# A change to a kernel

A Trainium2 kernel in Tile for eight cores. Each change is traced through the code before it is run; then its result is given, and at the end why.

## The inputs

From the reference program:

~~~python
kernel_name = 'mk_xattn_seq_d1_seqx_r4_64a91f'
~~~

The reference program's inputs, by name, type and shape, before any split over the cores:

~~~text
x: bfloat16 [16, 112, 320]
ctx_2048: bfloat16 [16, 375, 512]
fside_S_0: bfloat16 [112]
L0_xattn_W_q: bfloat16 [320, 320]
L0_xattn_W_k: bfloat16 [512, 320]
L0_xattn_W_v: bfloat16 [512, 320]
L0_xattn_W_k_ip: bfloat16 [512, 320]
L0_xattn_W_v_ip: bfloat16 [512, 320]
L0_xattn_W_out: bfloat16 [320, 320]
L0_xattn_b_out: bfloat16 [320]
~~~

## The kernel

This version passes the check below.

~~~python
from contextlib import ExitStack
from concourse import mybir
from concourse.bass import ds
from concourse.bass_primitives import MemoryType
from concourse.libnrt import (
    PhysicalAddress,
    get_dma_mask_from_physical,
    logical_to_physical_core_id,
)
F32 = mybir.dt.float32
BF = mybir.dt.bfloat16
ACT = mybir.ActivationFunctionType
ALU = mybir.AluOpType
AX = mybir.AxisListType
ET = mybir.EngineType
S, C, E, H, DH, T, NIP = 112, 320, 512, 20, 16, 371, 4
TB = 124
NT = (124, 124, 123)
VW_ = 21
CH = 4
CW = CH * S
CS = (128, 128, 64)
LSC = 2.0 ** 20
ZLO, ZHI = 2.0 ** -12, 2.0 ** 24
HC = C // 2
GROUPS = [list(range(8))]
def input_shard_spec():
    b8 = ("core_a", "core_b", "hbm")
    return {"x": (b8, None, None), "ctx_2048": (b8, None, None)}
def kernel(tc, ins, outs):
    nc = tc.nc
    x, ctx, fside = ins["x"], ins["ctx_2048"], ins["fside_S_0"]
    W = {k: ins["L0_xattn_" + k] for k in ("W_q", "W_k", "W_v", "W_k_ip", "W_v_ip", "W_out", "b_out")}
    out = outs[0]
    PE, V, A, G, SP = nc.tensor, nc.vector, nc.scalar, nc.gpsimd, nc.sync
    with ExitStack() as st:
        sb = st.enter_context(tc.sbuf_pool(name="sb", bufs=1))
        ps_s = st.enter_context(tc.psum_pool(name="ps_s", bufs=2))
        ps_y = st.enter_context(tc.psum_pool(name="ps_y", bufs=4))
        def t(shape, dt, name):
            return sb.tile(shape, dt, name=name)
        def bank(kind, shape, dt=F32):
            return {"s": ps_s, "y": ps_y}[kind].tile(shape, dt, name=kind)
        cx = [t([TB, 3, E], BF, f"cx{b}") for b in range(2)]
        ip_sb = t([8, E], BF, "ip_sb")
        wk = t([128, 4, C], BF, "wk")
        wv = t([128, 4, C + 8], BF, "wv")
        wki = t([128, 4, C], BF, "wki")
        wvi = t([128, 4, C], BF, "wvi")
        wq = t([128, 3, C], BF, "wq")
        wo = t([128, 3, C], BF, "wo")
        x_sb = t([S, 2, C], BF, "x_sb")
        fs_b = t([S, 1], BF, "fs_b")
        fs = t([S, 1], F32, "fs")
        wz = t([128, 512], BF, "wz")
        ident = t([128, 128], BF, "ident")
        m8 = t([128, 8], F32, "m8")
        m2 = t([128, 2], F32, "m2")
        sel = t([128, CH, CH], BF, "sel")
        NPT, NPR = 4, 3
        PT = [t([TB, 3, CW + 16], BF, f"PT{i}") for i in range(NPT)]
        PR = [t([TB, 3, CW + 16], BF, f"PR{i}") for i in range(NPR)]
        kT = [t([128, 3, 3 * TB + 4], BF, f"kT{b}") for b in range(2)]
        qb = [t([128, 3, 2, S], BF, f"qb{b}") for b in range(2)]
        va = [t([TB, 3, H, VW_], BF, f"va{b}") for b in range(2)]
        gat = [t([S, 7, C], BF, f"gat{b}") for b in range(2)]
        cT = [t([128, 4, 3 * TB], BF, f"cT{b}") for b in range(2)]
        U = [[t([TB, 3 * TB], BF, f"U{b}{i}") for i in range(3)] for b in range(2)]
        xT = t([128, 3, 2 * S], BF, "xT")
        qT = t([128, 3, 2 * S], BF, "qT")
        ipn = t([8, E], BF, "ipn")
        sq = t([8, E], F32, "sq")
        n2 = t([8, 1], F32, "n2")
        ipT = t([128, 4, 8], BF, "ipT")
        bdk = t([128, 3, 2, 8, 4], BF, "bdk")
        bdv = t([128, 3, 2, 8, 4], BF, "bdv")
        RW = CH * VW_ + CH
        rs = t([S, 10, RW], F32, "rs")
        w = [t([S, H], F32, f"w{b}") for b in range(2)]
        ez = [t([S, H], F32, f"ez{b}") for b in range(2)]
        rz = [t([S, H], F32, f"rz{b}") for b in range(2)]
        at = [t([S, H, DH], BF, f"at{b}") for b in range(2)]
        aT = [t([128, 3, S], BF, f"aT{b}") for b in range(2)]
        aip = t([S, 2, 80], F32, "aip")
        VWt = [t([97, C], BF, f"VW{b}") for b in range(2)]
        pbT = [t([97, S], BF, f"pbT{b}") for b in range(2)]
        zc = t([S, 10, CH], F32, "zc")
        zi = t([S, 10, CH], BF, "zi")
        zn = t([1, 10 * CH], F32, "zn")
        zs = t([1, 1], F32, "zs")
        ones = t([S, 1], BF, "ones")
        mr = t([S, CH], F32, "mr")
        pf = t([S, CH, T], BF, "pf")
        pts = t([TB, CH, 3, S], BF, "pts")
        kst = t([DH, CH, T + 1], BF, "kst")
        qst = t([DH, CH, S], BF, "qst")
        cxs = t([TB, 2, 3, E], BF, "cxs")
        vas = t([TB, 2, 3, H, VW_], BF, "vas")
        sqs = t([S, E], BF, "sqs")
        nst = t([S, CH], F32, "nst")
        pbx = t([80, S], BF, "pbx")
        nq = t([S, 10, CH], F32, "nq")
        dr = st.enter_context(tc.tile_pool(name="dr", bufs=1, space=MemoryType.DRAM))
        kd = dr.tile([2 * C, T + 1], BF, name="kd")
        qd = dr.tile([2 * C, S], BF, name="qd")
        osb = [t([S, C], BF, f"osb{b}") for b in range(2)]
        oview = out.rearrange("(r b) s c -> b s r c", b=2)
        def w512(w):
            return w[:, :].rearrange("(k p) c -> p k c", p=128)
        R = {}
        held = {}
        def setup():
            cv = [ctx[b, 0:372, :].rearrange("(p j) e -> p j e", j=3) for b in range(2)]
            A.preload_act_table_set("natural_log_exp_and_others")
            SP.dma_start(out=cx[0][:, 0, :], in_=cv[0][:, 0, :])
            SP.dma_start(out=cx[0][:, 1:3, :], in_=cv[0][:, 1:3, :])
            SP.dma_start(out=x_sb[:, 0, :], in_=x[0, :, :])
            SP.dma_start(out=wq[:, 0:2, :], in_=W["W_q"][0:256, :].rearrange("(k p) c -> p k c", p=128))
            SP.dma_start(out=wq[0:64, 2, :], in_=W["W_q"][256:320, :])
            for b in range(2):
                SP.dma_start(out=ip_sb[4 * b:4 * b + 4, :], in_=ctx[b, 371:375, :])
            SP.dma_start(out=wk[:], in_=w512(W["W_k"]))
            SP.dma_start(out=x_sb[:, 1, :], in_=x[1, :, :])
            SP.dma_start(out=wv[:, :, 0:C], in_=w512(W["W_v"]))
            SP.dma_start(out=cx[1][:], in_=cv[1])
            SP.dma_start(out=wki[:], in_=w512(W["W_k_ip"]))
            SP.dma_start(out=wvi[:], in_=w512(W["W_v_ip"]))
            SP.dma_start(out=wo[:, 0:2, :], in_=W["W_out"][0:256, :].rearrange("(k p) c -> p k c", p=128))
            SP.dma_start(out=wo[0:64, 2, :], in_=W["W_out"][256:320, :])
            V.memset(wz[:], 0.0)
            pz = bank("y", [128, 512])
            for _ in range(4):
                PE.matmul(pz[:], lhsT=wz[:, 0:128], rhs=wz[:], start=True, stop=True)
            G.memset(wq[64:128, 2, :].bitcast(F32), 0.0)
            G.memset(xT[64:128, 2, :].bitcast(F32), 0.0)
            G.memset(ident[:], 1.0)
            G.affine_select(out=ident[:], in_=ident[:], pattern=[[-1, 128]], compare_op=ALU.is_equal,
                            fill=0.0, base=0, channel_multiplier=1)
            G.memset(m8[:], DH ** -0.5)
            G.affine_select(out=m8[:], in_=m8[:], pattern=[[-16, 8]], compare_op=ALU.is_ge,
                            fill=0.0, base=0, channel_multiplier=1)
            G.affine_select(out=m8[:], in_=m8[:], pattern=[[16, 8]], compare_op=ALU.is_ge,
                            fill=0.0, base=15, channel_multiplier=-1)
            V.tensor_reduce(out=m2[:], in_=m8[:].rearrange("p (k s) -> p s k", s=2), axis=AX.X, op=ALU.add)
            G.dma_start(out=fs_b[:], in_=fside[:].unsqueeze(1))
            for b in range(2):
                G.memset(VWt[b][64:96, :].bitcast(F32), 0.0)
                G.memset(pbT[b][64:96, :].bitcast(F32), 0.0)
                G.memset(pbT[b][96:97, :], 1.0)
                G.dma_start(out=VWt[b][96:97, :], in_=W["b_out"][:].unsqueeze(0))
            for p_ in PT + PR:
                G.memset(p_[:, :, CW:CW + 16], 0.0)
            for b in range(2):
                G.memset(va[b][:, :, :, 16:17], 1.0)
                G.memset(kT[b][:, :, 3 * TB:], 0.0)
            G.memset(ones[:], 1.0)
            G.memset(sel[:], 0.0)
            G.memset(sel[:].rearrange("p a b -> p (a b)")[:, 0:CH * CH:CH + 1], 1.0)
            held["cc"] = st.enter_context(tc.collective(replica_groups=GROUPS, shared_outs=[g[:] for g in gat], sems=3))
            G.tensor_copy(out=fs[:], in_=fs_b[:])
        def ctr_half(b, pc, half, js=(0, 1, 2)):
            for j in js:
                for k in (2 * half, 2 * half + 1):
                    PE.transpose(pc[half][:, k % 2, j * TB:(j + 1) * TB], cx[b][:, j, 128 * k:128 * (k + 1)], ident[0:TB, 0:TB])
        def cev(b, pc, half, eng):
            (V.tensor_copy if eng is V else A.copy)(out=cT[b][:, 2 * half:2 * half + 2, :], in_=pc[half][:])
        def xtrans(b, kind="y"):
            bs = slice(b * S, (b + 1) * S)
            px = bank(kind, [128, 3, S], BF)
            for k in range(3):
                PE.transpose(px[0:CS[k], k, :], x_sb[:, b, 128 * k:128 * k + CS[k]], ident[0:S, 0:S])
            V.tensor_copy(out=xT[:, 0:2, bs], in_=px[:, 0:2, :])
            V.tensor_copy(out=xT[0:64, 2, bs], in_=px[0:64, 2, :])
        def qproj(b, kind="y"):
            bs = slice(b * S, (b + 1) * S)
            pq = bank(kind, [128, 3, S])
            for i in range(3):
                for k in range(3):
                    PE.matmul(pq[0:CS[i], i, :], lhsT=wq[:, k, 128 * i:128 * i + CS[i]], rhs=xT[:, k, bs],
                              start=k == 0, stop=k == 2)
            A.copy(out=qT[:, 0:2, bs], in_=pq[:, 0:2, :])
            A.copy(out=qT[0:64, 2, bs], in_=pq[0:64, 2, :])
        def qblk(b, eng, i0, i1):
            bs = slice(b * S, (b + 1) * S)
            n, m = CS[i0], i1 - i0
            eng.tensor_tensor(out=qb[b][0:n, i0:i1], in0=qT[0:n, i0:i1, bs].unsqueeze(2).broadcast_to([n, m, 2, S]),
                              in1=m2[0:n, :].unsqueeze(1).unsqueeze(3).broadcast_to([n, m, 2, S]), op=ALU.mult)
        def kproj(b, i, kind="y"):
            pk = bank(kind, [128, 420])[:, 0:3 * TB]
            for k in range(4):
                PE.matmul(pk[0:CS[i]], lhsT=wk[:, k, 128 * i:128 * i + CS[i]], rhs=cT[b][:, k, :], start=k == 0, stop=k == 3)
            A.copy(out=kT[b][0:CS[i], i, 0:3 * TB], in_=pk[0:CS[i]])
        def gram(b, i, kind="y"):
            pg = held["pg", b, i] = bank(kind, [TB, 3 * TB])
            for k in range(4):
                PE.matmul(pg[:, i * TB:], lhsT=cT[b][:, k, i * TB:(i + 1) * TB], rhs=cT[b][:, k, i * TB:], start=k == 0, stop=k == 3)
        def gevac(b, i):
            pg = held["pg", b, i]
            V.tensor_copy(out=U[b][i][:, i * TB:(i + 1) * TB], in_=pg[:, i * TB:(i + 1) * TB])
            if i < 2:
                A.mul(out=U[b][i][:, (i + 1) * TB:], in_=pg[:, (i + 1) * TB:], mul=2.0)
        def gram_(b, i):
            gram(b, i)
            gevac(b, i)
        def vproj(b, j, kind="y"):
            pv = bank(kind, [TB, C + 8])
            for k in range(4):
                PE.matmul(pv[:], lhsT=cT[b][:, k, j * TB:(j + 1) * TB], rhs=wv[:, k, :], start=k == 0, stop=k == 3)
            A.copy(out=va[b][:, j, :, 0:16], in_=pv[:, 0:C].rearrange("p (h d) -> p h d", d=16))
            V.tensor_copy(out=va[b][:, j, :, 17:21], in_=pv[:, C + 4 * b:C + 4 * b + 4].unsqueeze(1).broadcast_to([TB, H, 4]))
        def ip_sq():
            A.activation(out=sq[:], in_=ip_sb[:], func=ACT.Square, accum_out=n2[:])
        def ip_ln():
            V.tensor_scalar(out=n2[:], in0=n2[:], scalar1=1e-24, scalar2=None, op0=ALU.max)
            A.activation(out=n2[:], in_=n2[:], func=ACT.Ln, scale=LSC)
            A.activation(out=n2[:], in_=n2[:], func=ACT.Exp, scale=-0.5)
        def ip_nrm():
            V.tensor_scalar(out=ipn[:], in0=ip_sb[:], scalar1=n2[:], scalar2=0.5 * LSC, op0=ALU.mult, op1=ALU.mult)
        def ip_trans(kind="y"):
            pt = bank(kind, [128, 8, 8], BF)
            for k in range(4):
                PE.transpose(pt[:, k, :], ip_sb[:, 128 * k:128 * (k + 1)], ident[0:8, 0:8])
                PE.transpose(pt[:, 4 + k, :], ipn[:, 128 * k:128 * (k + 1)], ident[0:8, 0:8])
            V.tensor_copy(out=wv[:, :, C:C + 8], in_=pt[:, 4:8, :])
            V.tensor_copy(out=ipT[:], in_=pt[:, 0:4, :])
        def ip_kv(wt, bd, kind="y"):
            pk = bank(kind, [128, 3, 2, 4])
            for i in range(3):
                for k in range(4):
                    PE.matmul(pk[0:CS[i], i], lhsT=wt[:, k, 128 * i:128 * i + CS[i]], rhs=ipT[:, k, :], start=k == 0, stop=k == 3)
            for i in range(3):
                n, nh = CS[i], CS[i] // 16
                V.tensor_tensor(out=bd[0:n, i, :, 0:nh, :], in0=pk[0:n, i].unsqueeze(2).broadcast_to([n, 2, nh, 4]),
                                in1=m8[0:n, 0:nh].unsqueeze(1).unsqueeze(3).broadcast_to([n, 2, nh, 4]), op=ALU.mult)
        def ip_score(b, kind="y"):
            pa = bank(kind, [S, 80])
            for i in range(3):
                n, nh = CS[i], CS[i] // 16
                PE.matmul(pa[:, 32 * i:32 * i + 4 * nh], lhsT=qT[0:n, i, b * S:(b + 1) * S], rhs=bdk[0:n, i, b, 0:nh, :], start=True, stop=True)
            V.tensor_copy(out=aip[:, b, :], in_=pa[:])
        def ip_vw(b, late=False, kind="y"):
            pw = bank(kind, [80, C])
            for i in range(3):
                n, nh = CS[i], CS[i] // 16
                PE.matmul(pw[32 * i:32 * i + 4 * nh, :], lhsT=bdv[0:n, i, b, 0:nh, :], rhs=wo[0:n, i, :], start=True, stop=True)
            held["pw", b] = pw
            if not late:
                ip_vw_out(b)
        def ip_vw_out(b):
            A.mul(out=VWt[b][0:80, :], in_=held["pw", b][:], mul=DH ** 0.5)
        seq = [(b, c) for b in range(2) for c in range(5)]
        def score(ns, js):
            tiles = {n: bank("s", [128, 2, 512]) for n in ns}
            for j in js:
                o = (j - js[0]) * 2 * S
                for n in ns:
                    b, c = seq[n]
                    for p in range(2):
                        r = 64 * (c % 2) + 32 * p
                        PE.matmul(tiles[n][:, p, o:o + 2 * S], lhsT=kT[b][r:r + 32, c // 2, j * TB:j * TB + 128],
                                  rhs=qb[b][r:r + 32, c // 2, :, :], start=True, stop=True)
            for n in ns:
                for j in js:
                    o = (j - js[0]) * 2 * S
                    A.activation(out=PT[n % NPT][0:NT[j], j, 0:CW].rearrange("p (a f) -> p a f", a=2),
                                 in_=tiles[n][0:NT[j], :, o:o + 2 * S], func=ACT.Exp)
        def ymul(n, j, kind="y"):
            b, c = seq[n]
            P_, Q_ = PT[n % NPT], PR[n % NPR]
            y_ = bank(kind, [128, 512])
            for i2 in range(j + 1):
                PE.matmul(y_[0:NT[j], 0:CW], lhsT=U[b][i2][0:NT[i2], j * TB:j * TB + NT[j]],
                          rhs=P_[0:NT[i2], i2, 0:CW], start=i2 == 0, stop=i2 == j)
            V.tensor_tensor(out=Q_[0:NT[j], j, 0:CW], in0=y_[0:NT[j], 0:CW], in1=P_[0:NT[j], j, 0:CW], op=ALU.mult)
        def pv(r, n):
            b, c = seq[n]
            for hh in range(CH):
                for j in range(3):
                    PE.matmul(r[:, hh * VW_:(hh + 1) * VW_], lhsT=PT[n % NPT][0:NT[j], j, hh * S:hh * S + 128],
                              rhs=va[b][0:NT[j], j, CH * c + hh, :], start=j == 0, stop=j == 2)
        def pv_nsq(n, kind="y"):
            b, c = seq[n]
            r = bank(kind, [128, RW])
            pv(r, n)
            if 0 < n < 9:
                nsq(r[:, CH * VW_:], n - 1, (0,))
            m = RW if 0 < n < 9 else CH * VW_
            A.copy(out=rs[:, n, 0:m], in_=r[0:S, 0:m])
        def presum(n):
            Q_ = PR[n % NPR]
            G.tensor_tensor(out=Q_[:, 0, 0:CW], in0=Q_[:, 0, 0:CW], in1=Q_[:, 1, 0:CW], op=ALU.add)
            G.tensor_tensor(out=Q_[0:NT[2], 0, 0:CW], in0=Q_[0:NT[2], 0, 0:CW], in1=Q_[0:NT[2], 2, 0:CW], op=ALU.add)
        def nsq(q, n, js, first=True, last=True):
            for j in js:
                for hh in range(CH):
                    PE.matmul(q, lhsT=PR[n % NPR][0:NT[j], j, hh * S:hh * S + 128], rhs=sel[0:NT[j], hh, :],
                              start=first and j == js[0] and hh == 0, stop=last and j == js[-1] and hh == CH - 1)
        tl = [dict(fu=t([S, H, 4], F32, f"fu{b}"), mx=t([S, H], F32, f"mx{b}"), sm=t([S, H], F32, f"sm{b}"),
                   pb=t([S, H, 4], BF, f"pb{b}")) for b in range(2)]
        def rv(b, c0, c1):
            return rs[:, 5 * b + c0:5 * b + c1, 0:CH * VW_].rearrange("p c (h w) -> p c h w", w=VW_)
        def hv(x_, c0, c1):
            return x_[:, CH * c0:CH * c1].rearrange("p (c h) -> p c h", h=CH)
        def tail_ez(b, c0, c1):
            z = rv(b, c0, c1)[:, :, :, 16]
            V.scalar_tensor_tensor(out=hv(ez[b], c0, c1), in0=z, scalar=1e-24, in1=z, op0=ALU.mult, op1=ALU.mult)
        def tail_rz(b, c0, c1):
            V.reciprocal(out=hv(rz[b], c0, c1), in_=rv(b, c0, c1)[:, :, :, 16])
        def tail_a(b, c0, c1, eng):
            eng.tensor_tensor(out=at[b][:, CH * c0:CH * c1, :].rearrange("p (c h) d -> p c h d", h=CH), in0=rv(b, c0, c1)[:, :, :, 0:16],
                              in1=hv(rz[b], c0, c1).unsqueeze(3).broadcast_to([S, c1 - c0, CH, DH]), op=ALU.mult)
        def tail_w(b, c0, c1, src=None):
            if src is None:
                src = rs[:, 5 * b + c0 + 1:5 * b + c1 + 1, CH * VW_:]
            V.tensor_tensor(out=hv(w[b], c0, c1), in0=src, in1=hv(ez[b], c0, c1), op=ALU.max)
        def tail_ln(b):
            A.activation(out=w[b][:], in_=w[b][:], func=ACT.Ln, scale=LSC)
            A.activation(out=w[b][:], in_=w[b][:], func=ACT.Exp, scale=-0.5)
        def tail_at(b, i0, i1, kind="y"):
            pa = bank(kind, [128, 3, S], BF)
            for i in range(i0, i1):
                PE.transpose(pa[0:CS[i], i, :], at[b][:, 8 * i:8 * i + CS[i] // 16, :], ident[0:S, 0:S])
            if i0 == 0:
                A.copy(out=aT[b][:, 0:2, :], in_=pa[:, 0:2, :])
            if i1 == 3:
                A.copy(out=aT[b][0:64, 2, :], in_=pa[0:64, 2, :])
        def tail_c1(b):
            d = tl[b]
            fu = d["fu"]
            V.tensor_tensor(out=fu[:].rearrange("p (c h) n -> p c h n", h=CH), in0=rv(b, 0, 5)[:, :, :, 17:21],
                            in1=hv(w[b], 0, 5).unsqueeze(3).broadcast_to([S, 5, CH, 4]), op=ALU.mult)
        def tail_c2(b):
            fu = tl[b]["fu"]
            V.tensor_tensor(out=fu[:], in0=fu[:], in1=aip[:, b, :].rearrange("p (h n) -> p h n", n=4), op=ALU.add)
        def tail_c3(b):
            d = tl[b]
            mx = d["mx"]
            V.tensor_reduce(out=mx[:], in_=d["fu"][:], axis=AX.X, op=ALU.max)
        def tail_c4(b):
            d = tl[b]
            fu = d["fu"]
            V.tensor_tensor(out=fu[:], in0=fu[:], in1=d["mx"][:].unsqueeze(2).broadcast_to([S, H, 4]), op=ALU.subtract)
        def tail_ex(b):
            fu = tl[b]["fu"]
            A.activation(out=fu[:], in_=fu[:], func=ACT.Exp)
        def tail_d1(b):
            d = tl[b]
            sm = d["sm"]
            V.tensor_reduce(out=sm[:], in_=d["fu"][:], axis=AX.X, op=ALU.add)
        def tail_d2(b):
            sm = tl[b]["sm"]
            V.reciprocal(out=sm[:], in_=sm[:])
        def tail_d3g(b):
            d = tl[b]
            G.tensor_scalar(out=d["sm"][:], in0=d["sm"][:], scalar1=fs[:], scalar2=None, op0=ALU.mult)
            G.tensor_tensor(out=d["pb"][:], in0=d["fu"][:], in1=d["sm"][:].unsqueeze(2).broadcast_to([S, H, 4]), op=ALU.mult)
        def tail_d3(b):
            d = tl[b]
            pb = d["pb"]
            V.scalar_tensor_tensor(out=pb[:], in0=d["fu"][:], scalar=fs[:], in1=d["sm"][:].unsqueeze(2).broadcast_to([S, H, 4]),
                                   op0=ALU.mult, op1=ALU.mult)
        def tail_pt(b, kind="y", via=None):
            d = tl[b]
            pp = bank(kind, [80, S], BF)
            PE.transpose(pp[:], d["pb"][:], ident[0:S, 0:S])
            if via is not None:
                V.tensor_copy(out=via[:], in_=pp[:])
                G.tensor_copy(out=pbT[b][0:80, :], in_=via[:])
                return
            (V.tensor_copy if b else A.copy)(out=pbT[b][0:80, :], in_=pp[:])
        def tail_o(b, kind="y"):
            tl[b]["po"] = [bank(kind, [S, HC]) for _ in range(2)]
            tail_ox(b)
        def tail_ox(b):
            po = tl[b]["po"]
            for v in range(2):
                PE.matmul(po[v][:], lhsT=ident[0:S, 0:S], rhs=x_sb[:, b, HC * v:HC * v + HC], start=True, stop=False)
        def tail_oa(b, i0, i1):
            for i in range(i0, i1):
                for v in range(2):
                    PE.matmul(tl[b]["po"][v][:], lhsT=aT[b][0:CS[i], i, :], rhs=wo[0:CS[i], i, HC * v:HC * v + HC],
                              start=False, stop=False)
        def tail_e(b):
            d = tl[b]
            po = d["po"]
            for v in range(2):
                PE.matmul(po[v][:], lhsT=pbT[b][:], rhs=VWt[b][:, HC * v:HC * v + HC], start=False, stop=True)
            A.copy(out=osb[b][:, 0:HC], in_=po[0][:])
            (V.tensor_copy if b else A.copy)(out=osb[b][:, HC:C], in_=po[1][:])
        def z_excess(c0, c1):
            z = rs[:, c0:c1, 0:CH * VW_].rearrange("p c (h w) -> p c h w", w=VW_)[:, :, :, 16]
            G.tensor_scalar(out=zc[:, c0:c1], in0=z, scalar1=ZLO, scalar2=ZHI, op0=ALU.max, op1=ALU.min)
            G.tensor_tensor(out=zi[:, c0:c1], in0=zc[:, c0:c1], in1=z, op=ALU.subtract)
        def z_sum():
            pc = bank("y", [1, 10 * CH])
            PE.matmul(pc[:], lhsT=ones[:], rhs=zi[:], start=True, stop=True)
            A.activation(out=zn[:], in_=pc[:], func=ACT.Copy, accum_out=zs[:])
        def z_load():
            return nc.values_load(zs[:].bitcast(mybir.dt.int32), engines=(ET.PE, ET.DVE, ET.Activation, ET.Pool, ET.SP),
                                  skip_runtime_bounds_check_because="only compared, never used as an address")
        def redo():
            for b in range(2):
                for src, dst, c0, c1 in ((kT[b], kd, 0, T + 1), (qT, qd, b * S, (b + 1) * S)):
                    r0 = b * C
                    A.dma_start(out=dst[r0:r0 + 256, :].rearrange("(i p) t -> p i t", p=128), in_=src[:, 0:2, c0:c1])
                    A.dma_start(out=dst[r0 + 256:r0 + C, :], in_=src[0:64, 2, c0:c1])
                V.tensor_copy(out=cxs[:, b], in_=cx[b][:])
                V.tensor_copy(out=vas[:, b], in_=va[b][:])
            with tc.For_i(0, 2) as b:
                with tc.For_i(0, 5) as c:
                    redo_chunk(b, c, b * 5 + c)
            for b in range(2):
                tail_ez(b, 0, 5)
                tail_w(b, 0, 5, nq[:, 5 * b:5 * b + 5, :])
                tail_ln(b)
                tail_rz(b, 0, 5)
                tail_a(b, 0, 5, V)
                for f in (tail_c1, tail_c2, tail_c3, tail_c4, tail_ex):
                    f(b)
            tail_at(0, 0, 3, "s")
            tail_at(1, 0, 3, "s")
            for po in tl[0]["po"]:
                PE.matmul(po[:], lhsT=wz[:, 0:S], rhs=wz[:, 0:HC], start=False, stop=True)
            tail_ox(0)
            tail_oa(0, 0, 3)
            for f in (tail_d1, tail_d2, tail_d3):
                f(0)
            tail_pt(0, "s", via=pbx)
        def redo_chunk(b, c, n):
            A.dma_start(out=kst[:], in_=kd[ds(n * 64, 64), :].rearrange("(h d) t -> d h t", d=DH))
            A.dma_start(out=qst[:], in_=qd[ds(n * 64, 64), :].rearrange("(h d) s -> d h s", d=DH))
            f = bank("s", [128, 2, 512])
            r, p_s = f[0:S, 0, 0:CH * VW_].rearrange("p (h w) -> p h w", w=VW_), f[0:S, 1, 0:T]
            for h in range(CH):
                PE.matmul(p_s, lhsT=qst[:, h, :], rhs=kst[:, h, 0:T], start=True, stop=True)
                V.tensor_reduce(out=mr[:, h:h + 1], in_=p_s, axis=AX.X, op=ALU.max)
                V.tensor_scalar(out=mr[:, h:h + 1], in0=mr[:, h:h + 1], scalar1=-(DH ** -0.5), scalar2=None, op0=ALU.mult)
                A.activation(out=pf[:, h, :], in_=p_s, func=ACT.Exp, bias=mr[:, h:h + 1], scale=DH ** -0.5)
                p_t = bank("s", [TB, 3, S], BF)
                for j in range(3):
                    PE.transpose(p_t[0:NT[j], j, :], pf[:, h, j * TB:j * TB + NT[j]], ident[0:S, 0:S])
                A.copy(out=pts[:, h, 0:2, :], in_=p_t[:, 0:2, :])
                A.copy(out=pts[0:NT[2], h, 2, :], in_=p_t[0:NT[2], 2, :])
                p_c = bank("s", [S, E])
                for j in range(3):
                    PE.matmul(p_c[:], lhsT=pts[0:NT[j], h, j, :], rhs=cxs[0:NT[j], ds(b, 1), j, :], start=j == 0, stop=j == 2)
                A.activation(out=sqs[:], in_=p_c[:], func=ACT.Square, accum_out=nst[:, h:h + 1])
            for h in range(CH):
                for j in range(3):
                    PE.matmul(r[:, h, :], lhsT=pts[0:NT[j], h, j, :], rhs=vas[0:NT[j], ds(b, 1), j, ds(c * CH + h, 1), :],
                              start=j == 0, stop=j == 2)
            V.tensor_copy(out=rs[:, ds(n, 1), 0:CH * VW_], in_=f[0:S, 0:1, 0:CH * VW_])
            V.tensor_copy(out=nq[:, ds(n, 1), :], in_=nst[:].unsqueeze(1))
        def warm(n, w=CW, kind="s"):
            pz = bank(kind, [128, 512])
            for _ in range(n):
                PE.matmul(pz[:, 0:w], lhsT=wz[:, 0:128], rhs=wz[:, 0:w], start=True, stop=True)
        def send(b):
            cc = held["cc"]
            recv = cc.sems[b]
            for arm in tc.SwitchCoreId([ET.Pool, ET.SP]):
                base = arm.logical - arm.logical % 8
                rank = arm.logical % 8
                phys = [logical_to_physical_core_id(base + r, arm.node_id_4, trn_type="TRN2") for r in range(8)]
                assert phys[rank] == arm.pa.phys
                if rank == 0:
                    cc.wait_entry_barrier(synchronizes=[gat[b][:]])
                    n = sum(bin(get_dma_mask_from_physical(phys[r], phys[0])).count("1") for r in range(1, 8))
                    cc.wait_inc(recv, n, acquire=[gat[b][:]])
                    SP.dma_start(out=oview[b][:, 0, :], in_=osb[b][:])
                    SP.dma_start(out=oview[b][:, 1:8, :], in_=gat[b][:])
                else:
                    mask = get_dma_mask_from_physical(phys[rank], phys[0])
                    pa = PhysicalAddress.from_phys(phys[0], node_id=arm.node_id_4)
                    cc.remote_dma(gat[b][:, rank - 1, :], osb[b][:], remote_sem=recv, pid=pa.pnc, routing_id=pa.rid,
                                  dma_engine_mask=mask, local_sem=cc.sems[2])
                    if b == 1:
                        cc.wait_inc(cc.sems[2], 2 * bin(mask).count("1"), acquire_for_writing=[o[:] for o in osb],
                                    block_collective=True)
        with tc.manual_schedule(engines={ET.PE, ET.DVE, ET.Activation, ET.Pool, ET.SP}):
            setup()
            pc0 = [bank("s", [128, 2, 3 * TB], BF) for _ in range(2)]
            ctr_half(0, pc0, 0, (0,))
            ctr_half(0, pc0, 1, (0,))
            ctr_half(0, pc0, 0, (1, 2))
            cev(0, pc0, 0, V)
            ctr_half(0, pc0, 1, (1, 2))
            cev(0, pc0, 1, A)
            ip_sq()
            xtrans(0)
            gram(0, 0)
            qproj(0)
            gevac(0, 0)
            ip_ln()
            qblk(0, V, 0, 2)
            kproj(0, 0)
            ip_nrm()
            gram(0, 1)
            gram(0, 2)
            gevac(0, 1)
            gevac(0, 2)
            xtrans(1)
            score((0, 1), (0, 1))
            ip_trans()
            qblk(0, V, 2, 3)
            qproj(1)
            qblk(1, G, 0, 2)
            qblk(1, G, 2, 3)
            vproj(0, 0)
            vproj(0, 1)
            vproj(0, 2)
            score((0, 1), (2,))
            def f_ct1(half):
                if half == 0:
                    held["pc"] = [bank("y", [128, 2, 3 * TB], BF) for i in range(2)]
                ctr_half(1, held["pc"], half)
                cev(1, held["pc"], half, (V, A)[half])
            fill = {
                (0, 0): lambda: kproj(0, 1),
                (0, 2): lambda: f_ct1(0),
                (0, 3): lambda: f_ct1(1),
                (1, 0): lambda: score((2, 3), (0, 1)),
                (1, 1): lambda: kproj(0, 2),
                (1, 2): lambda: kproj(1, 0),
                (1, 3): lambda: score((2, 3), (2,)),
                (2, 0): lambda: gram_(1, 0),
                (2, 2): lambda: gram_(1, 1),
                (3, 0): lambda: (score((4,), (0, 1)), score((4,), (2,))),
                (3, 1): lambda: gram_(1, 2),
                (3, 2): lambda: vproj(1, 0),
                (4, 0): lambda: score((5, 6), (0, 1)),
                (4, 1): lambda: vproj(1, 1),
                (4, 2): lambda: vproj(1, 2),
                (4, 3): lambda: (score((5, 6), (2,))),
                (5, 0): lambda: kproj(1, 1),
                (5, 1): lambda: (tail_ez(0, 0, 5), tail_rz(0, 0, 5), tail_a(0, 0, 5, G)),
                (5, 2): lambda: ip_kv(wki, bdk),
                (5, 3): lambda: ip_kv(wvi, bdv),
                (6, 0): lambda: (tail_w(0, 0, 5), score((7, 8), (0, 1))),
                (6, 1): lambda: (tail_ln(0), kproj(1, 2)),
                (6, 2): lambda: (tail_c1(0), ip_score(0)),
                (6, 3): lambda: (tail_c2(0), score((7, 8), (2,))),
                (7, 0): lambda: (tail_c3(0), ip_score(1)),
                (7, 1): lambda: tail_c4(0),
                (7, 2): lambda: tail_ex(0),
                (7, 3): lambda: tail_d1(0),
                (8, 0): lambda: (score((9,), (0, 1)), score((9,), (2,)), tail_d2(0)),
                (8, 1): lambda: tail_d3g(0),
                (8, 2): lambda: tail_at(0, 0, 3),
            }
            for n in range(9):
                def slot(k):
                    if (n, k) in fill:
                        fill[n, k]()
                ymul(n, 0)
                slot(0)
                ymul(n, 1)
                slot(1)
                ymul(n, 2)
                slot(2)
                if n < 8:
                    pv_nsq(n)
                if n < 8:
                    presum(n)
                slot(3)
            ymul(9, 0)
            pv_nsq(8, "s")
            z_excess(0, 8)
            tail_rz(1, 0, 4)
            ymul(9, 1)
            tail_a(1, 0, 4, G)
            ymul(9, 2)
            pv_nsq(9, "s")
            z_excess(8, 10)
            tail_pt(0, "s")
            q9 = bank("y", [128, 2, CH])
            nsq(q9[:, 0, :], 8, (0, 1, 2))
            nsq(q9[:, 1, :], 9, (0, 1), last=False)
            tail_ez(1, 0, 5)
            tail_rz(1, 4, 5)
            tail_a(1, 4, 5, G)
            tail_w(1, 0, 3)
            nsq(q9[:, 1, :], 9, (2,), first=False)
            tail_w(1, 3, 5, q9[0:S])
            tail_ln(1)
            ip_vw(0, late=True, kind="s")
            z_sum()
            ip_vw_out(0)
            tail_at(1, 0, 3)
            tail_o(0)
            tail_oa(0, 0, 3)
            tail_c1(1)
            tail_c2(1)
            tail_c3(1)
            tail_c4(1)
            warm(1, 128)
            zv = z_load()
            tail_ex(1)
            with tc.If(zv != 0, preferred_fallthrough_block=True):
                redo()
            tail_e(0)
            send(0)
            ip_vw(1)
            tail_o(1, "s")
            tail_d1(1)
            tail_d2(1)
            tail_d3(1)
            tail_pt(1)
            tail_oa(1, 0, 3)
            tail_e(1)
            send(1)
~~~

## The check

Each version is built for the chip and then run in the instruction-level simulator with its race detector on. The run must end, and the outputs must be finite and agree with the reference within bounds. A version can fail by a data race, a semaphore race, a deadlock, NaN or inf, wrong values, a read of memory that it has not written, or a refusal by the build. The simulator fills memory that was never written with NaN and refuses most reads of bytes that still belong to an earlier tile. Tile gives a tile its slot at its first write; tiles of one tag take their slots in the order in which the code first writes them, while other ready work may be reordered; a deadlock over slots is found when the kernel is built.

## Change 1, to the kernel above

~~~diff
--- before.py
+++ after.py
@@ -176,15 +176,24 @@
             pq = bank(kind, [128, 3, S])
             for i in range(3):
                 for k in range(3):
-                    PE.matmul(pq[0:CS[i], i, :], lhsT=wq[:, k, 128 * i:128 * i + CS[i]], rhs=xT[:, k, bs],
-                              start=k == 0, stop=k == 2)
+                    for h in range(b + 1 if i == 2 else 1):
+                        PE.matmul(pq[64 * h:64 * h + CS[i], i, :], lhsT=wq[:, k, 128 * i:128 * i + CS[i]], rhs=xT[:, k, bs],
+                                  start=k == 0, stop=k == 2)
             A.copy(out=qT[:, 0:2, bs], in_=pq[:, 0:2, :])
-            A.copy(out=qT[0:64, 2, bs], in_=pq[0:64, 2, :])
+            A.copy(out=qT[0:64 + 64 * b, 2, bs], in_=pq[0:64 + 64 * b, 2, :])
         def qblk(b, eng, i0, i1):
             bs = slice(b * S, (b + 1) * S)
-            n, m = CS[i0], i1 - i0
-            eng.tensor_tensor(out=qb[b][0:n, i0:i1], in0=qT[0:n, i0:i1, bs].unsqueeze(2).broadcast_to([n, m, 2, S]),
-                              in1=m2[0:n, :].unsqueeze(1).unsqueeze(3).broadcast_to([n, m, 2, S]), op=ALU.mult)
+            r, m = (slice(64 * b, 64 * b + 64) if i0 == 2 else slice(0, 128)), i1 - i0
+            n = r.stop - r.start
+            eng.tensor_tensor(out=qb[b][r, i0:i1], in0=qT[r, i0:i1, bs].unsqueeze(2).broadcast_to([n, m, 2, S]),
+                              in1=m2[r, :].unsqueeze(1).unsqueeze(3).broadcast_to([n, m, 2, S]), op=ALU.mult)
+        def kproj2():
+            pk = [bank("y", [128, 420])[:, 0:3 * TB] for _ in range(2)]
+            for k in range(4):
+                for b in range(2):
+                    PE.matmul(pk[b][64 * b:64 * b + 64], lhsT=wk[:, k, 256:C], rhs=cT[b][:, k, :], start=k == 0, stop=k == 3)
+            for b in range(2):
+                A.copy(out=kT[b][64 * b:64 * b + 64, 2, 0:3 * TB], in_=pk[b][64 * b:64 * b + 64])
         def kproj(b, i, kind="y"):
             pk = bank(kind, [128, 420])[:, 0:3 * TB]
             for k in range(4):
@@ -248,7 +257,9 @@
                 ip_vw_out(b)
         def ip_vw_out(b):
             A.mul(out=VWt[b][0:80, :], in_=held["pw", b][:], mul=DH ** 0.5)
-        seq = [(b, c) for b in range(2) for c in range(5)]
+        seq = [(0, c) for c in range(5)] + [(1, c) for c in range(4, -1, -1)]
+        def row0(b, c):
+            return 64 * b if c == 4 else 64 * (c % 2)
         def score(ns, js):
             tiles = {n: bank("s", [128, 2, 512]) for n in ns}
             for j in js:
@@ -256,7 +267,7 @@
                 for n in ns:
                     b, c = seq[n]
                     for p in range(2):
-                        r = 64 * (c % 2) + 32 * p
+                        r = row0(b, c) + 32 * p
                         PE.matmul(tiles[n][:, p, o:o + 2 * S], lhsT=kT[b][r:r + 32, c // 2, j * TB:j * TB + 128],
                                   rhs=qb[b][r:r + 32, c // 2, :, :], start=True, stop=True)
             for n in ns:
@@ -285,7 +296,7 @@
             if 0 < n < 9:
                 nsq(r[:, CH * VW_:], n - 1, (0,))
             m = RW if 0 < n < 9 else CH * VW_
-            A.copy(out=rs[:, n, 0:m], in_=r[0:S, 0:m])
+            A.copy(out=rs[:, 5 * b + c, 0:m], in_=r[0:S, 0:m])
         def presum(n):
             Q_ = PR[n % NPR]
             G.tensor_tensor(out=Q_[:, 0, 0:CW], in0=Q_[:, 0, 0:CW], in1=Q_[:, 1, 0:CW], op=ALU.add)
@@ -311,7 +322,8 @@
                               in1=hv(rz[b], c0, c1).unsqueeze(3).broadcast_to([S, c1 - c0, CH, DH]), op=ALU.mult)
         def tail_w(b, c0, c1, src=None):
             if src is None:
-                src = rs[:, 5 * b + c0 + 1:5 * b + c1 + 1, CH * VW_:]
+                o = 5 * b + (-1 if b else 1)
+                src = rs[:, o + c0:o + c1, CH * VW_:]
             V.tensor_tensor(out=hv(w[b], c0, c1), in0=src, in1=hv(ez[b], c0, c1), op=ALU.max)
         def tail_ln(b):
             A.activation(out=w[b][:], in_=w[b][:], func=ACT.Ln, scale=LSC)
@@ -400,10 +412,10 @@
                                   skip_runtime_bounds_check_because="only compared, never used as an address")
         def redo():
             for b in range(2):
-                for src, dst, c0, c1 in ((kT[b], kd, 0, T + 1), (qT, qd, b * S, (b + 1) * S)):
+                for src, dst, c0, c1, t0 in ((kT[b], kd, 0, T + 1, 64 * b), (qT, qd, b * S, (b + 1) * S, 0)):
                     r0 = b * C
                     A.dma_start(out=dst[r0:r0 + 256, :].rearrange("(i p) t -> p i t", p=128), in_=src[:, 0:2, c0:c1])
-                    A.dma_start(out=dst[r0 + 256:r0 + C, :], in_=src[0:64, 2, c0:c1])
+                    A.dma_start(out=dst[r0 + 256:r0 + C, :], in_=src[t0:t0 + 64, 2, c0:c1])
                 V.tensor_copy(out=cxs[:, b], in_=cx[b][:])
                 V.tensor_copy(out=vas[:, b], in_=va[b][:])
             with tc.For_i(0, 2) as b:
@@ -520,31 +532,30 @@
                 (0, 2): lambda: f_ct1(0),
                 (0, 3): lambda: f_ct1(1),
                 (1, 0): lambda: score((2, 3), (0, 1)),
-                (1, 1): lambda: kproj(0, 2),
-                (1, 2): lambda: kproj(1, 0),
+                (1, 1): lambda: kproj2(),
                 (1, 3): lambda: score((2, 3), (2,)),
                 (2, 0): lambda: gram_(1, 0),
+                (2, 1): lambda: kproj(1, 1),
                 (2, 2): lambda: gram_(1, 1),
-                (3, 0): lambda: (score((4,), (0, 1)), score((4,), (2,))),
+                (3, 0): lambda: score((4, 5), (0, 1)),
                 (3, 1): lambda: gram_(1, 2),
                 (3, 2): lambda: vproj(1, 0),
-                (4, 0): lambda: score((5, 6), (0, 1)),
+                (3, 3): lambda: score((4, 5), (2,)),
                 (4, 1): lambda: vproj(1, 1),
                 (4, 2): lambda: vproj(1, 2),
-                (4, 3): lambda: (score((5, 6), (2,))),
-                (5, 0): lambda: kproj(1, 1),
-                (5, 1): lambda: (tail_ez(0, 0, 5), tail_rz(0, 0, 5), tail_a(0, 0, 5, G)),
+                (5, 0): lambda: score((6, 7), (0, 1)),
+                (5, 1): lambda: (tail_ez(0, 0, 5), tail_rz(0, 0, 5), tail_a(0, 0, 5, G), kproj(1, 0)),
                 (5, 2): lambda: ip_kv(wki, bdk),
-                (5, 3): lambda: ip_kv(wvi, bdv),
-                (6, 0): lambda: (tail_w(0, 0, 5), score((7, 8), (0, 1))),
-                (6, 1): lambda: (tail_ln(0), kproj(1, 2)),
+                (5, 3): lambda: (score((6, 7), (2,)), ip_kv(wvi, bdv)),
+                (6, 0): lambda: (tail_w(0, 0, 4), tail_w(0, 4, 5, rs[:, 9:10, CH * VW_:])),
+                (6, 1): lambda: tail_ln(0),
                 (6, 2): lambda: (tail_c1(0), ip_score(0)),
-                (6, 3): lambda: (tail_c2(0), score((7, 8), (2,))),
+                (6, 3): lambda: (tail_c2(0), score((8, 9), (0, 1))),
+                (7, 3): lambda: (tail_d1(0), score((8, 9), (2,))),
                 (7, 0): lambda: (tail_c3(0), ip_score(1)),
                 (7, 1): lambda: tail_c4(0),
                 (7, 2): lambda: tail_ex(0),
-                (7, 3): lambda: tail_d1(0),
-                (8, 0): lambda: (score((9,), (0, 1)), score((9,), (2,)), tail_d2(0)),
+                (8, 0): lambda: tail_d2(0),
                 (8, 1): lambda: tail_d3g(0),
                 (8, 2): lambda: tail_at(0, 0, 3),
             }
@@ -565,23 +576,24 @@
                 slot(3)
             ymul(9, 0)
             pv_nsq(8, "s")
-            z_excess(0, 8)
-            tail_rz(1, 0, 4)
+            z_excess(0, 6)
+            z_excess(7, 10)
+            tail_rz(1, 1, 5)
             ymul(9, 1)
-            tail_a(1, 0, 4, G)
+            tail_a(1, 1, 5, G)
             ymul(9, 2)
             pv_nsq(9, "s")
-            z_excess(8, 10)
+            z_excess(5, 7)
             tail_pt(0, "s")
             q9 = bank("y", [128, 2, CH])
-            nsq(q9[:, 0, :], 8, (0, 1, 2))
-            nsq(q9[:, 1, :], 9, (0, 1), last=False)
+            nsq(q9[:, 1, :], 8, (0, 1, 2))
+            nsq(q9[:, 0, :], 9, (0, 1), last=False)
             tail_ez(1, 0, 5)
-            tail_rz(1, 4, 5)
-            tail_a(1, 4, 5, G)
-            tail_w(1, 0, 3)
-            nsq(q9[:, 1, :], 9, (2,), first=False)
-            tail_w(1, 3, 5, q9[0:S])
+            tail_rz(1, 0, 1)
+            tail_a(1, 0, 1, G)
+            tail_w(1, 2, 5)
+            nsq(q9[:, 0, :], 9, (2,), first=False)
+            tail_w(1, 0, 2, q9[0:S])
             tail_ln(1)
             ip_vw(0, late=True, kind="s")
             z_sum()
~~~

### Trace

1. The hunks in order.
 - `qproj`: for b=1, i=2, a second product goes to `pq[64:128, 2, :]`, and the copy covers 128 rows of `qT`.
 - `qblk`: block 2 uses rows `64*b : 64*b+64` of `qb`, `qT`, `m2`.
 - `kproj2`: new, two "y" tiles, block 2 of both batches.
 - `seq`, `row0`, `score`: batch 1 runs c = 4..0; c=4 of batch 1 sits at row 64.
 - `pv_nsq`: stores at `rs[:, 5*b + c]`.
 - `tail_w`: source offset -1 for b=1.
 - `redo`: source rows of `kT` block 2.
 - `fill`: reordered slots.
 - End section: ranges of `z_excess`, `tail_rz`, `tail_a`, `tail_w`, and the `q9` columns.

2. `qproj(1)`, i=2. Does the start of h=1 disturb h=0 between k steps? The h=0 output lies on partitions 0-63 and h=1 on 64-127 of one bank. The Trainium skill's PSUM page says a `first_mm` clears bits per bank × written 32-partition quadrants, so the two groups have separate bits. Blocks 0 and 1 are finished, and clearing bits leaves their data. `pq` is 3·112·4 = 1344 bytes, one bank. The operand `wq[:, k, 256:320]` has 64 columns, and rows 64-127 of k=2 are zeroed in both `wq` and `xT`. The copy of `pq[0:128, 2]` reads only written rows for b=1; for b=0 it reads 0-63. Sound.

3. `qblk(1, G, 2, 3)` has r = 64..127, n = 64, m = 1. Is the mask right there? `m2[p, s]` is nonzero for the parity of p//16; p=64 gives 4, parity 0, the same as p=0. All operands are in SBUF, legal for GpSimd. For i0=0 the range is 0..127, as `CS[0]` gave.

4. `kproj2` writes `pk[0][0:64]` and `pk[1][64:128]`, in two tiles, hence two banks, each contracted over k=0..3. It needs `cT[1]`, whose halves are evacuated in slots (0,2) and (0,3), before (1,1). The copies fill `kT[0][0:64, 2]` and `kT[1][64:128, 2]`. The pad columns 372..375 are zeroed on all 128 partitions by `G.memset(kT[b][:, :, 3 * TB:], 0.0)`. The "y" tag has four slots, and the tiles before and after are evacuated next to their use, so the queues do not cross.

5. `score`. n=4 is (0,4): rows 0 and 32. n=5 is (1,4): rows 64 and 96 of block 2, exactly where steps 3 and 4 wrote. n=6 (1,3) uses rows 64.. of block 1, n=9 (1,0) rows 0.. of block 0. Could two row tiles meet in one bank? Bank p of tile n only ever gets row `row0 + 32p` within a call, and each call takes new "s" tiles. Closed.

6. When is each `kT` block ready? `kproj(1,1)` at (2,1) precedes score (6,7) at (5,0). `kproj(1,0)` at (5,1) precedes score (8,9) at (6,3). `kproj(0,1)` at (0,0) precedes (1,0). Block 2 at (1,1) precedes (3,0).

7. `PT` reuse with four buffers. Slot (3,0) writes PT[0] and PT[1]; their readers n=0 and n=1 have finished in program order. Slot (5,0) writes PT[2], PT[3], last read at n=2, 3. Slot (6,3) writes PT[0], PT[1], last read by `pv_nsq(4)` and `pv_nsq(5)`. Third parts come at (3,3), (5,3), (7,3), before `ymul(4,2)`, `ymul(6,2)`, `ymul(8,2)`. `va[1]` is complete at (4,2) and `U[1]` at (3,1), both before n=5.

8. Rows of `rs`. n = 0..4 go to rows 0..4; n=5 → 9, 6 → 8, 7 → 7, 8 → 6, 9 → 5. The norm of n-1 rides in the row of n: norms 0..3 in rows 1..4, norm 4 in row 9, norm 5 (c=4) in row 8, norm 6 (c=3) in row 7, norm 7 (c=2) in row 6. `tail_w(0,0,4)` reads rows 1..4, then row 9 for c=4, after `pv_nsq(5)`. `tail_w(1,2,5)` has o=4 and reads rows 6..8, for c=2,3,4. All match.

9. `q9`. Norm 8 is c=1, in column group 1; norm 9 is c=0, in group 0. The start of group 0 comes after group 1 is finished, and the last part adds with `first=False` onto bits that remain set. `tail_w(1, 0, 2, q9[0:S])` maps 0 and 1 properly.

10. Early tail reads. After `pv_nsq(8, "s")`, rows 0..4 and 6..9 exist. `tail_rz(1, 1, 5)` and `tail_a(1, 1, 5, G)` read rows 6..9: written. `tail_rz(1, 0, 1)` reads row 5 after `pv_nsq(9, "s")`: written.

11. Does `z_excess` keep to the same set? `z_excess(0, 6)` takes `z = rs[:, 0:6, ...]`, column 16 of each head, so it covers rows 0, 1, 2, 3, 4 and 5. Row 5 is 5·1+0, chunk (1,0), which is n=9. Its sole writer on the normal path is `A.copy(out=rs[:, 5 * b + c, 0:m], ...)` inside `pv_nsq(9, "s")`, printed after `ymul(9, 1)` and `ymul(9, 2)`. No memset touches `rs`, and `redo` comes much later.

12. Could scheduling save it? Under `manual_schedule`, and by tracked dependences, a read written earlier in the program precedes the later write; the copy into row 5 must even wait for the read. So the first `G.tensor_scalar` of `z_excess(0, 6)` reads 16 = 4·4 bytes per partition of row 5, from a tile with `bufs=1` that nothing filled there. The old call `z_excess(0, 8)` read n=0..7, all written.

13. Does the later `z_excess(5, 7)` repair it? It writes `zc` and `zi` rows 5 and 6 before `z_sum`, so the final sum would be clean. The earlier read still happens, of bytes the simulator holds as NaN. `z_excess(7, 10)` reads rows 7..9, written.

14. `redo`: `kT[b]` source rows `64*b`, `qT` rows 0..63, valid for both batches, as step 2 shows. `n = b * 5 + c` fits the new row layout.

15. Weighing: layout, banks, slots and norms hold. The one fault is certain on every schedule: GpSimd reads row 5 of `rs` before its first write. Its values are NaN in passing, yet the cause is a read of never-written memory, and it should be met at that read. A pass would require that this read of discarded data goes unchecked.

Verdict before the run: it reads memory that it has not written, or goes out of bounds (chance of passing: 5 in 100).

### Result

The version read memory that it had not written, or went out of bounds.

~~~text
concourse.bass_interp.WorkerFailure: Worker process crashed during simulation: 1 (exit code 1), 2 (exit code 1), 3 (exit code 1), 4 (exit code 1), 5 (exit code 1), 6 (exit code 1), 7 (exit code 1), 8 (exit code 1)
Worker 1 raised RuntimeError: Attempt to read data for sbuf tensor rs_151 (id: 54) accessed memory that's partially uninitialized
(The other workers' errors are in this exception's `raised`, and on stderr.)
~~~

## Trying a fix

Steps 11 and 12 found this fault. The tensor `rs_151` of the message is `rs`, and its "partially uninitialized" bytes are row 5, which `z_excess(0, 6)` reads before `pv_nsq(9, "s")` writes it. The repair here leaves row 5 alone until that copy.

~~~diff
--- before.py
+++ after.py
@@ -577,6 +577,6 @@
             ymul(9, 0)
             pv_nsq(8, "s")
-            z_excess(0, 6)
-            z_excess(7, 10)
+            z_excess(0, 5)
+            z_excess(6, 10)
             tail_rz(1, 1, 5)
             ymul(9, 1)
@@ -584,5 +584,5 @@
             ymul(9, 2)
             pv_nsq(9, "s")
-            z_excess(5, 7)
+            z_excess(5, 6)
             tail_pt(0, "s")
             q9 = bank("y", [128, 2, CH])
~~~

After `pv_nsq(8, "s")` rows 0 to 4 and 6 to 9 are written, exactly what the two early calls now read; the last call reads row 5 after `pv_nsq(9, "s")`. All ten rows reach `z_sum` once. No tile or bank is added. The remaining risk is a second fault behind this one, in the new row tiles of block 2 or the reordered score slots, but their rows, readiness and slot order hold on recount. Chance of passing: 88 in 100.

The patched version passed the check.

The run confirms that with row 5 read only after `pv_nsq(9, "s")` nothing else stops the check; the patched version was not run on a chip. The patch cures the fault and gives up no part of the change. It also moves row 6 from the late call to the early one, which the fault did not require; no run tested that move alone. Whether `redo` ran is not shown.

## Why change 1 failed

The rule comes from the check's statement and the message: a read of memory never written, like this one of an SBUF tile by a GpSimd `tensor_scalar`, is refused, even where a later write replaces the result before anything uses it. Before the change the row index in `rs` equalled n, so a range that ended below the latest `pv_nsq` held only written rows.

On a chip, from the code, the early read would only put stale values into `zc` and `zi` row 5, which `z_excess(5, 7)` overwrites before `z_sum` reads `zi`. The outputs would be unharmed (not run).

The trace in hindsight. The forecast before the run was right. Steps 11 and 12 decided it, and they hold.

The message settles step 15's doubt whether a read of discarded data goes unchecked: it is refused. The pass of the patched version supports the layout, norm and slot traces of steps 2 to 10 on the path it ran; whether `redo` ran in it is not shown.

To carry over. When a change alters the order in which chunks fill the rows of a result tile, list the rows written at each partial read and compare them with the range of that call; a contiguous range that was safe in the old order can include a row that is now written only after the read.
